# A change to a kernel

A Trainium2 kernel in raw Bass. Each change is traced through the code before it is run; then its result is given, and at the end why.

## The inputs

The reference program's inputs, by name, type and shape:

~~~text
L0_attn_x: float32 [16, 256, 128]
L0_attn_W1: float32 [128, 256]
L0_attn_b1: float32 [256]
L0_attn_W2: float32 [128, 256]
L0_attn_b2: float32 [256]
L0_attn_conv_w: float32 [256, 4]
L0_attn_conv_b: float32 [256]
L0_attn_A_log: float32 [256, 16]
L0_attn_x_proj_w: float32 [256, 96]
L0_attn_dt_proj_w: float32 [64, 256]
L0_attn_dt_proj_b: float32 [256]
L0_attn_D_skip: float32 [256]
L0_attn_Wo: float32 [256, 128]
L0_attn_bo: float32 [128]
L0_ffn_wqkv: float32 [2, 128, 1536]
L0_ffn_q_scale: float32 [2, 64]
L0_ffn_k_scale: float32 [2, 64]
L0_ffn_wo: float32 [2, 512, 128]
L0_ffn_ln_g: float32 [2, 128]
L0_ffn_ln_b: float32 [2, 128]
L0_ffn_w1: float32 [2, 128, 682]
L0_ffn_b1: float32 [2, 682]
L0_ffn_w2: float32 [2, 341, 128]
L0_ffn_b2: float32 [2, 128]
~~~

## The kernel

This version passes the check below. Parts that the changes do not touch are left out, as marked.

~~~python
import math
import numpy as np
import concourse.bass as bass
from concourse import mybir
from contextlib import ExitStack
F32 = mybir.dt.float32
BF16 = mybir.dt.bfloat16
ALU = mybir.AluOpType
ACT = mybir.ActivationFunctionType
AX = mybir.AxisListType
def below(v, k):
    return isinstance(v, int) and v < k
def build(nc, a, out):
    NSEQ, S, D = a["L0_attn_x"].shape
    CH = a["L0_attn_W1"].shape[1]
    NH = CH // 128
    NST = a["L0_attn_A_log"].shape[1]
    RANK = a["L0_attn_dt_proj_w"].shape[0]
    PAIRS = NSEQ // 2
    T = 2 * S
    NG = NST // 2
    XB = T // 128
# ... lines 23 to 25 left out
    DEPTH, _, HID = a["L0_ffn_w2"].shape[0], 0, a["L0_ffn_w2"].shape[1]
    HD = a["L0_ffn_q_scale"].shape[1]
    INNER = a["L0_ffn_wo"].shape[1]
    HEADS = INNER // HD
    HP = HEADS // 2
    NC = -(-HID // 128)
    CW = [min(128, HID - 128 * c) for c in range(NC)]
    TILES = PAIRS * XB
    ctx = ExitStack()
    with ctx:
# ... lines 36 to 42 left out
        ones_mean = sb("ones_mean", [128, 128])
        onehot_src = sb("onehot_src", [3 * BC, BC])
        onehot = sb("onehot", [3 * BC, BC, 128], BF16)
        w1 = sb("w1", [128, CH])
# ... lines 47 to 51 left out
        b1 = sb("b1", [128, NH])
# ... lines 53 to 60 left out
        xT = sb("xT", [128, NSEQ, S + 1])
        eps = sb("eps", [128, 1])
# ... lines 63 to 69 left out
        F = []
        for l in range(DEPTH):
            F.append(dict(
                wqkv=sb(f"wqkv{l}", [128, 3 * INNER]), wo=sb(f"wof{l}", [128, INNER // 128, D]),
                w1=sb(f"w1f{l}", [128, 2 * HID]), w2=sb(f"w2f{l}", [128, NC, D]),
                lg=sb(f"lg{l}", [128, 1]), lb=sb(f"lb{l}", [128, 1]), b1=sb(f"b1f{l}", [128, 2 * NC]),
# ... lines 76 to 109 left out
        pY = mps("pY", [128, NH, T])
# ... lines 111 to 113 left out
        fsb = lambda name, shape: fscope.enter_context(nc.sbuf_tensor(name, shape, F32))
# ... lines 115 to 117 left out
        hn = fsb("hn", [128, PAIRS, T])
        lin = fsb("lin", [128, T])
        lc = fsb("lc", [128, T])
        lsq = fsb("lsq", [128, T])
        lr = fsb("lr", [128, T])
        ascope = ExitStack()
        fsb = lambda name, shape: ascope.enter_context(nc.sbuf_tensor(name, shape, F32))
# ... lines 125 to 148 left out
        fsb = lambda name, shape: lscope.enter_context(nc.sbuf_tensor(name, shape, F32))
        gl = fsb("gl", [128, NC, T])
        mm_ = fsb("mm_", [128, NC, T])
# ... lines 152 to 162 left out
        pS = fps(s1, "pS", [128, 2, HP, 128])
        pV = fps(s1, "pV", [128, INNER])
# ... lines 165 to 171 stand in the diff
        pLm = fps(s1, "pLm", [128, 2, T])
        pLv = fps(s1, "pLv", [128, 2, T])
        pLt = fps(s1, "pLt", [128, 2, T])
        s1.close()
        ffn_loaded = sem("ffn_loaded")
        tabs = sem("tabs")
        x0_saved = sem("x0_saved")
        ATT_PER_LAYER = {n: TILES for n in """ht qk_ps v_ps rot sqd ssr ssl ssi ssd lnd lsd rnd addd qkd tps qk_ev mxs ptp pt_ev v_ev pvd o_ev""".split()}
        ATT_PER_LAYER |= {n: 2 * TILES for n in ("simd", "mxr", "mxd", "expd", "rsd", "pnorm")} | {"wod": PAIRS, "xud": PAIRS}
        LN_PER_STAGE = {n: PAIRS for n in "lin lmean lcent lsq lvar lrl lrstd lnorm".split()} | {"ltp": 0, "lev": 0}
        FF_PER_LAYER = {n: NC * PAIRS for n in "g u ge m o".split()} | {"x": PAIRS}
        ATT = {n: sem("att_" + n) for n in ATT_PER_LAYER}
        LNS = {n: sem("ln_" + n) for n in LN_PER_STAGE}
        FF = {n: sem("ff_" + n) for n in FF_PER_LAYER}
        b1_ps = sem("b1_ps")
        b1_done = sem("b1_done")
        def counted(per, k):
            return {n: k * v for n, v in per.items()}
# ... lines 190 to 274 left out
        FFN_LOADED = 16 * len(ffn_list)
# ... lines 276 to 284 left out
        def xs(i):
            return xT[:, bass.ds(2 * i, 2), 1:S + 1]
        def seqs(ap):
            return ap.rearrange("p (s t) -> p s t", s=2)
# ... lines 289 to 302 left out
        def _(sp):
# ... lines 304 to 312 left out
            L, L0 = LNS, counted(LN_PER_STAGE, DEPTH)
# ... lines 314 to 323 left out
        def _(pe):
# ... lines 325 to 382 left out
            def variance_rows(n):
                pe.wait_ge(sq, n + 1)
                nc.tensor.matmul(pW[:, 1, :], ones_mean[:], rsq[:], start=True, stop=True).then_inc(var_ps, 1)
            def mean_rows(n):
                pe.wait_ge(resid, n + 1)
                nc.tensor.matmul(pW[:, 0, :], ones_mean[:], rb[:], start=True, stop=True).then_inc(mean_ps, 1)
            def step(i, first, last):
                for g in range(NG):
# ... lines 391 to 428 left out
                    if g == 0 and not first:
                        sum_states(i - 1, NG - 1)
# ... lines 431 to 436 stand in the diff
                        mm.then_inc(y_init, 1)
                    if g > 0:
# ... lines 439 to 444 left out
            xdt_rows(0)
# ... lines 446 to 451 stand in the diff
            pe.wait_ge(gate_e, PAIRS)
            out_rows(PAIRS - 1)
            mean_rows(PAIRS - 1)
            variance_rows(PAIRS - 1)
# ... lines 456 to 468 stand in the diff
                rows = hn[:, bass.ds(i, 1), :].rearrange("p o t -> p (o t)")
# ... lines 470 to 481 stand in the diff
                def qk_rows(t, j):
                    pe.wait_ge(A["ht"], A0["ht"] + t + 1)
                    if not below(t, 1):
# ... lines 485 to 489 left out
                def v_rows(t, j):
                    if not below(t, 1):
                        pe.wait_ge(A["v_ev"], A0["v_ev"] + t)
                    nc.tensor.matmul(pV[:], hT[:, j, :], f["wqkv"][:, 2 * INNER:3 * INNER],
# ... lines 494 to 531 left out
                def mix(t, j):
                    pos = j % 2
                    pe.wait_ge(A["pt_ev"], A0["pt_ev"] + t + 1)
                    pe.wait_ge(A["v_ev"], A0["v_ev"] + t + 1)
                    if not below(t, 1):
                        pe.wait_ge(A["o_ev"], A0["o_ev"] + t)
                    for hp in range(HP):
                        for par in range(2):
                            hc_ = slice(HD * (2 * hp + par), HD * (2 * hp + par + 1))
                            o = pE[64 * par:64 * par + 64, 128 * hp:128 * hp + 128]
# ... lines 542 to 547 left out
                def project(i):
                    pe.wait_ge(A["o_ev"], A0["o_ev"] + XB * (i + 1))
# ... lines 550 to 570 stand in the diff
                        if not last:
                            qk_rows(t + 4, j)
# ... lines 573 to 581 stand in the diff
                        if not (last and j >= XB - 2):
                            sims(t + 2, (j + 2) % XB, 0)
                        if not first and not last:
                            if j == 1:
                                pe.wait_ge(L["lcent"], L0["lcent"] + i)
                            if j == 2:
                                pe.wait_ge(L["lrl"], L0["lrl"] + i)
                        if not (last and j >= XB - 3):
                            v_rows(t + 3, (j + 3) % XB)
                        if not (last and j >= XB - 2):
                            sims(t + 2, (j + 2) % XB, 1)
# ... lines 593 to 600 left out
                turn_qk(1, 1)
                sims(1, 1, 0)
# ... lines 603 to 615 stand in the diff
                    pe.wait_ge(L["lin"], L0["lin"] + n + 1)
                    if not below(n, 2):
                        pe.wait_ge(L["lcent"], L0["lcent"] + n - 1)
                    nc.tensor.matmul(pLm[:, q, :], ones_mean[:], lin_b[q][:], start=True, stop=True).then_inc(L["lmean"], 1)
                def variance(n, q):
                    pe.wait_ge(L["lsq"], L0["lsq"] + n + 1)
                    if not below(n, 2):
                        pe.wait_ge(L["lrl"], L0["lrl"] + n - 1)
                    nc.tensor.matmul(pLv[:, q, :], ones_mean[:], lsq_b[q][:], start=True, stop=True).then_inc(L["lvar"], 1)
                def turn(n, q):
                    pe.wait_ge(L["lnorm"], L0["lnorm"] + n + 1)
                    if not below(n, 2):
                        pe.wait_ge(L["lev"], L0["lev"] + n - 1)
                    for b in range(XB):
                        mm = nc.tensor.transpose(pLt[:, q, 128 * b:128 * b + 128], foT[q][:, 128 * b:128 * b + 128], ident[:])
                    mm.then_inc(L["ltp"], 1)
# ... lines 632 to 640 stand in the diff
            def feed(l):
                f, Q, Q0 = F[l], FF, counted(FF_PER_LAYER, l)
                def down(i, c):
                    w = CW[c]
                    pe.wait_ge(Q["m"], Q0["m"] + NC * i + c + 1)
                    if c == 0 and not below(i, 1):
                        pe.wait_ge(Q["x"], Q0["x"] + i)
                    nc.tensor.matmul(pO[:], f["w2"][0:w, c, :], mm_[0:w, c, :], start=(c == 0), stop=(c == NC - 1)).then_inc(Q["o"], 1)
                def step(i):
                    up(l, i, 0)
# ... lines 651 to 661 stand in the diff
                attention(l)
                feed(l)
                pe.wait_ge(FF["x"], PAIRS * (l + 1))
            last_norm(DEPTH)
        @block.scalar
        def _(act):
            nc.scalar.preload_act_table_set("natural_log_exp_and_others")
            act.wait_ge(consts_p, 1)
            act.wait_ge(first_loaded, FIRST_LOADED)
            def x_copy(n):
                act.wait_ge(xt_ps, n + 1)
                nc.scalar.copy(xs(n), seqs(pW[:, 0, :])).then_inc(x_t, 1)
# ... lines 674 to 680 left out
            def u_sigmoid(n, first):
                act.wait_ge(u_conv, n + 1)
                nc.scalar.activation(uacc[:], uacc[:], ACT.Exp, scale=-1.0).then_inc(sig_e, 1)
                act.wait_ge(sig_e, n + 1)
                nc.scalar.activation(uacc[:], uacc[:], ACT.Ln, bias=one[:]).then_inc(sig_l, 1)
# ... lines 686 to 689 left out
                nc.scalar.activation(u[:], uacc[:], ACT.Exp, scale=-1.0).then_inc(u_sig, 1)
# ... lines 691 to 698 left out
            def softplus(n, first):
# ... lines 700 to 708 left out
                nc.scalar.activation(sp_l[:], sp_l[:], ACT.Exp, scale=-1.0).then_inc(sp_e, 1)
# ... lines 710 to 722 left out
            def decay(n, g, k0):
# ... lines 724 to 727 left out
                for k in range(2):
                    for h in range(NH):
                        mm = nc.scalar.activation(dA[g % NDA][:, k, h, :, 1:S], delta[:, h, :, 1:S], ACT.Exp,
                                                  scale=nA[:, h, 2 * g + k:2 * g + k + 1])
# ... lines 732 to 742 left out
            def rsqrt(n):
# ... lines 744 to 748 left out
                nc.scalar.activation(rstd[:], rstd[:], ACT.Exp, scale=-0.5).then_inc(rstd_done, 1)
            def step(i, first, last):
                for g in range(NG):
                    if g + 1 < NG and g + 1 in ON_POOL:
                        c_copy(i, g + 1)
                    if g == 5 and not last:
                        softplus(i + 1, False)
                    if g + 2 < NG:
                        decay(i, g + 2, NG * i)
                    if g == 4 and not last:
                        xdt_copy(i + 1)
                        bc_copy(i + 1, False)
                    if not last:
                        if g == 0:
                            x_copy(i + 1)
                        if g == 1:
                            u_bias(i + 1, False)
                        if g == 3:
                            u_sigmoid(i + 1, False)
                    if g == 4 and not first:
                        square(i - 1)
                    if g == 6 and not first:
                        rsqrt(i - 1)
                    if g == 7:
                        if not last:
                            decay(i + 1, 0, NG * (i + 1))
                            if 0 in ON_POOL:
                                c_copy(i + 1, 0)
                        gates(i, first)
                        if not last:
                            decay(i + 1, 1, NG * (i + 1))
# ... lines 780 to 782 left out
            nc.scalar.activation(nA[:], nA[:], ACT.Exp).then_inc(a_exp, 1)
# ... lines 784 to 792 left out
            pairs(act, step)
            square(PAIRS - 1)
            rsqrt(PAIRS - 1)
# ... lines 796 to 801 stand in the diff
                def square(t):
                    act.wait_ge(A["rot"], A0["rot"] + t + 1)
                    if not below(t, 1):
                        act.wait_ge(A["ssr"], A0["ssr"] + t)
                    nc.scalar.activation(qk_sq[:], pA[:], ACT.Square).then_inc(A["sqd"], 1)
                def lengths_ln(t):
                    act.wait_ge(A["ssd"], A0["ssd"] + t + 1)
                    if not below(t, 1):
                        act.wait_ge(A["lsd"], A0["lsd"] + t)
                    nc.scalar.activation(lns[:], ssc[:], ACT.Ln).then_inc(A["lnd"], 1)
                def lengths_exp(t, j):
# ... lines 813 to 816 left out
                    nc.scalar.activation(rn[j % 2][:], lsum[:], ACT.Exp, scale=-0.5).then_inc(A["rnd"], 1)
# ... lines 818 to 823 left out
                def exps(t, j, par):
                    act.wait_ge(A["mxd"], A0["mxd"] + 2 * t + par + 1)
                    if not below(t, 1):
                        act.wait_ge(A["rsd"], A0["rsd"] + 2 * t - 1 + par)
                    for hp in range(HP):
                        h = par * HP + hp
                        mm = nc.scalar.activation(P[j % 2][:, h, :], pS[:, par, hp, :], ACT.Exp, scale=sc8[j % 2][:, h:h + 1],
                                                  bias=nb[j % 2][:, h:h + 1], accum_out=psums[:, h:h + 1])
                    mm.then_inc(A["expd"], 1)
# ... lines 833 to 849 stand in the diff
                        p_copy(t)
                        if not (last and j == XB - 1):
                            exps(t + 1, j + 1, 0)
                        if not (last and j >= XB - 2):
                            qk_copy(t + 2, j)
# ... lines 855 to 861 stand in the diff
                            square(t + 4)
                        o_copy(t, j)
# ... lines 864 to 872 stand in the diff
                square(1)
                qk_copy(0, 0)
# ... lines 875 to 879 left out
                square(2)
                lengths_ln(2)
# ... lines 882 to 890 stand in the diff
                    act.wait_ge(L["lcent"], L0["lcent"] + n + 1)
                    if not below(n, 2):
                        act.wait_ge(L["lvar"], L0["lvar"] + n - 1)
                    nc.scalar.activation(lsq_b[q][:], lc_b[q][:], ACT.Square).then_inc(L["lsq"], 1)
                def rsqrt(n, q):
                    act.wait_ge(L["lvar"], L0["lvar"] + n + 1)
                    if not below(n, 2):
                        act.wait_ge(L["lnorm"], L0["lnorm"] + n - 1)
                    nc.scalar.activation(lr_b[q][:], pLv[:, q, :], ACT.Ln, bias=eps[:]).then_inc(L["lrl"], 1)
                    act.wait_ge(L["lrl"], L0["lrl"] + n + 1)
                    nc.scalar.activation(lr_b[q][:], lr_b[q][:], ACT.Exp, scale=-0.5).then_inc(L["lrstd"], 1)
                def rows_copy(n, q, reused):
                    act.wait_ge(L["ltp"], L0["ltp"] + n + 1)
# ... lines 904 to 925 left out
            def feed(l):
                f, Q, Q0 = F[l], FF, counted(FF_PER_LAYER, l)
                act.wait_ge(b1_done, 1)
                def step(i, first):
                    for c in range(NC):
                        w = CW[c]
# ... lines 932 to 941 stand in the diff
                    nc.scalar.preload_act_table_set("natural_log_exp_and_others")
                attention(l)
                feed(l)
                act.wait_ge(FF["x"], PAIRS * (l + 1))
            nc.scalar.preload_act_table_set("natural_log_exp_and_others")
            last_norm(DEPTH)
        @block.vector
        def _(dve):
# ... lines 950 to 964 left out
            def inject(n, g, k0):
# ... lines 966 to 969 left out
                nc.vector.tensor_tensor(hb[g % NHB][:], du[:].rearrange("p (h t) -> p h t", h=NH).unsqueeze(1).to_broadcast([128, 2, NH, T]),
                                        pB[:].unsqueeze(2).to_broadcast([128, 2, NH, T]), ALU.mult).then_inc(dbu, 1)
            def recur(g, k0):
# ... lines 973 to 975 left out
                nc.vector.tensor_tensor_scan(flat, dA[g % NDA][:].rearrange("p k h s t -> p (k h s t)"), flat, 0.0,
                                             ALU.mult, ALU.add).then_inc(scan, 1)
            def product(n, g):
# ... lines 979 to 982 left out
                nc.vector.tensor_tensor(hc[g % 2][:], hb[g % NHB][:], pC[:].unsqueeze(2).to_broadcast([128, 2, NH, T]),
                                        ALU.mult).then_inc(hc_dve, 1)
# ... lines 985 to 1000 left out
            def delta_add(n, k1):
# ... lines 1002 to 1004 left out
                nc.vector.tensor_tensor(delta[:].rearrange("p h s t -> p (h s t)"), sp_m[:].rearrange("p h t -> p (h t)"),
                                        sp_l[:].rearrange("p h t -> p (h t)"), ALU.add).then_inc(delta_done, 1)
            def du_mul(n):
                dve.wait_ge(delta_done, n + 1)
                nc.vector.tensor_tensor(du[:], delta[:].rearrange("p h s t -> p (h s t)"),
                                        u[:].rearrange("p h s t -> p (h s t)"), ALU.mult).then_inc(du_done, 1)
            def step(i, first, last):
                for g in range(NG):
                    inject(i, g, NG * i)
                    if g == NG - 1 and not last:
                        delta_add(i + 1, NG * i + NG)
                    recur(g, NG * i)
                    if g == NG - 1 and not last:
                        du_mul(i + 1)
                    if g in ON_DVE:
                        product(i, g)
                    if g == 2 and not last:
                        conv(i + 1, False)
                    if not first:
                        if g == 1:
                            y_gate(i - 1, NG * i)
                        if g == 2:
                            residual(i - 1)
                        if g == 3:
                            center(i - 1)
                        if g == 7:
                            normal(i - 1)
# ... lines 1032 to 1042 left out
            nc.vector.tensor_scalar(nA[:], nA[:], -1.0, None, ALU.mult).then_inc(consts_v, 1)
            dve.wait_ge(ffn_loaded, FFN_LOADED)
            nc.vector.tensor_copy(identb[:], ident[:])
            nc.vector.tensor_copy(maskb[:], maskf[:].unsqueeze(2).to_broadcast([128, 2, 4, 128]))
            for l in range(DEPTH):
                f = F[l]
                for pos in range(2):
                    nc.vector.tensor_tensor(f["tc"][:, pos], rot_c[:, pos], f["qk_scale"][:], ALU.mult)
                    for r in range(2):
                        mm = nc.vector.tensor_tensor(f["ts"][:, pos, :, 32 * r:32 * r + 32], rot_s[:, pos, :, 32 * r:32 * r + 32],
                                                     f["qk_scale"][:, :, 32 - 32 * r:64 - 32 * r], ALU.mult)
# ... lines 1054 to 1059 stand in the diff
            center(PAIRS - 1)
# ... lines 1061 to 1075 stand in the diff
                def shift(n, j):
                    t, pos = XB * n + j, j % 2
                    if not below(t, XB):
                        dve.wait_ge(A["v_ps"], A0["v_ps"] + t - XB + 1)
                    sq_ = bass.ds(2 * n + j // 2, 1)
                    nc.vector.tensor_copy(hT[0:64, j, :], xT[0:64, sq_, 1 + 128 * pos:129 + 128 * pos].rearrange("p o t -> p (o t)"))
                    nc.vector.tensor_copy(hT[64:128, j, :], xT[64:128, sq_, 128 * pos:128 + 128 * pos].rearrange("p o t -> p (o t)")).then_inc(A["ht"], 1)
                def rotate(t, j):
                    pos = j % 2
                    dve.wait_ge(A["qk_ps"], A0["qk_ps"] + t + 1)
                    if not below(t, 2):
# ... lines 1087 to 1094 left out
                def lengths(t):
                    dve.wait_ge(A["sqd"], A0["sqd"] + t + 1)
                    nc.vector.tensor_reduce(ss[:], qk_sq[:].rearrange("p c (h d) -> p (c h) d", d=HD), AX.X, ALU.add).then_inc(A["ssr"], 1)
# ... lines 1098 to 1104 left out
                    nc.vector.scalar_tensor_tensor(out=ssc[:, 1, :], in0=ss[:], scalar=LEN_MIN, in1=ssi[:],
                                                   op0=ALU.max, op1=ALU.mult).then_inc(A["ssd"], 1)
                def log_sum(t):
# ... lines 1108 to 1110 left out
                    nc.vector.tensor_tensor(lsum[:], lns[:, 0, :], lns[:, 1, :], ALU.add).then_inc(A["lsd"], 1)
                def scales(t, j):
                    dve.wait_ge(A["rnd"], A0["rnd"] + t + 1)
                    nc.vector.tensor_scalar(sc8[j % 2][:].rearrange("p (c h) -> p c h", c=2),
                                            rn[j % 2][:, 0:HEADS].rearrange("p (h c) -> p c h", c=2), 8.0, None, ALU.mult).then_inc(A["mxs"], 1)
                def maxima(t, j, par):
# ... lines 1117 to 1121 left out
                    nc.vector.scalar_tensor_tensor(out=nb[j % 2][:, hs], in0=mx[:, hs], scalar=-1.0, in1=sc8[j % 2][:, hs],
                                                   op0=ALU.mult, op1=ALU.mult).then_inc(A["mxd"], 1)
                def v_copy(t, j):
                    dve.wait_ge(A["v_ps"], A0["v_ps"] + t + 1)
                    nc.vector.tensor_copy(V[j][:], pV[:])
                    if j % 2:
                        mm = nc.vector.tensor_copy(Vm[j][0:64, :], pV[0:64, :])
                    else:
                        mm = nc.vector.tensor_copy(Vm[j + 1][64:128, :], pV[64:128, :])
                    mm.then_inc(A["v_ev"], 1)
                def inverse(t, par):
                    dve.wait_ge(A["expd"], A0["expd"] + 2 * t + par + 1)
                    if not below(t, 1):
                        dve.wait_ge(A["pnorm"], A0["pnorm"] + 2 * t - 1 + par)
                    hs = slice(HP * par, HP * par + HP)
                    nc.vector.reciprocal(rs[:, hs], psums[:, hs]).then_inc(A["rsd"], 1)
# ... lines 1138 to 1161 stand in the diff
                            v_copy(t + 2, (j + 2) % XB)
                        if not (last and j >= XB - 3):
                            lengths(t + 3)
                        if j == 0 and not first:
                            add_x(i - 1)
# ... lines 1167 to 1173 stand in the diff
                            log_sum(t + 3)
                        if not (last and j >= XB - 2):
                            scales(t + 2, j)
                        if not last and j < XB - 1:
                            shift(i + 1, j + 1)
                        if not (last and j >= XB - 2):
                            maxima(t + 2, j, 0)
                        if not (last and j == XB - 1):
                            inverse(t + 1, 1)
                        if not (last and j >= XB - 2):
                            maxima(t + 2, j, 1)
# ... lines 1185 to 1204 left out
                maxima(1, 1, 1)
                rotate(3, 3)
# ... lines 1207 to 1217 stand in the diff
                    if not below(n, 2):
                        dve.wait_ge(L["lcent"], L0["lcent"] + n - 1)
                    nc.vector.tensor_tensor(seqs(lin_b[q][:]), xs(n), x0T[:, bass.ds(2 * n, 2), :], ALU.add).then_inc(L["lin"], 1)
                def center(n, q):
                    dve.wait_ge(L["lmean"], L0["lmean"] + n + 1)
                    if not below(n, 2):
                        dve.wait_ge(L["lnorm"], L0["lnorm"] + n - 1)
                        dve.wait_ge(L["lsq"], L0["lsq"] + n - 1)
                    nc.vector.tensor_tensor(lc_b[q][:], lin_b[q][:], pLm[:, q, :], ALU.subtract).then_inc(L["lcent"], 1)
                def normal(n, q):
                    dve.wait_ge(L["lrstd"], L0["lrstd"] + n + 1)
                    if not below(n, 2):
                        dve.wait_ge(L["ltp"], L0["ltp"] + n - 1)
                    nc.vector.tensor_tensor(foT[q][:], lc_b[q][:], lr_b[q][:], ALU.mult).then_inc(L["lnorm"], 1)
# ... lines 1232 to 1240 left out
                with dve.Fori(1, PAIRS // 2 - 1) as i:
# ... lines 1242 to 1245 left out
                    add_in(2 * i + 3, 1)
                    normal(2 * i + 1, 1)
# ... lines 1248 to 1254 stand in the diff
                    dve.wait_ge(Q["ge"], Q0["ge"] + NC * i + c + 1)
# ... lines 1256 to 1262 stand in the diff
                    nc.vector.scalar_tensor_tensor(out=xs(n), in0=seqs(pO[:]), scalar=f["b2"][:, 0:1], in1=xs(n),
                                                   op0=ALU.add, op1=ALU.add).then_inc(Q["x"], 1)
                def step(i, first):
                    gated(i, 0)
                    if not first:
# ... lines 1268 to 1281 stand in the diff
        def _(pool):
            nc.gpsimd.memset(ones_mean[:], 1.0 / D)
            nc.gpsimd.memset(eps[:], EPS)
            nc.gpsimd.memset(one[:], 1.0)
            nc.gpsimd.memset(xT[:, :, 0:1], 0.0)
# ... lines 1287 to 1290 left out
            def hold():
                nc.gpsimd.tensor_tensor(held[:], one[:], one[:], ALU.mult)
            def split(n):
                pool.wait_ge(bc_f_done, n + 1)
                hold()
                nc.gpsimd.tensor_scalar(bc_t[:], bc_f[:], third[:, 0:1], 0.0, ALU.mult, ALU.add).then_inc(part, 1)
                pool.wait_ge(part, 3 * n + 1)
                nc.gpsimd.tensor_tensor(bc_r[:], bc_f[:], bc_t[:], ALU.subtract).then_inc(part, 1)
                pool.wait_ge(part, 3 * n + 2)
                hold()
                nc.gpsimd.tensor_scalar(bc_t[:], bc_r[:], third[:, 1:2], 0.0, ALU.mult, ALU.add).then_inc(part, 1)
            def split_end(n, k1):
# ... lines 1303 to 1305 left out
                nc.gpsimd.tensor_tensor(bc_s[:], bc_r[:], bc_t[:], ALU.subtract).then_inc(bc_split, 1)
            def readout(n, g):
# ... lines 1308 to 1312 left out
                nc.gpsimd.tensor_tensor(hc[g % 2][:], hb[g % NHB][:], csb[:, g % 2, :, :].unsqueeze(2).to_broadcast([128, 2, NH, T]),
                                        ALU.mult).then_inc(hc_pool, 1)
            def step(i, first, last):
                for g in range(NG):
                    readout(i, g)
                    if g == NG - 3 and not last:
                        split(i + 1)
                    if g == NG - 2 and not last:
                        split_end(i + 1, NG * i + NG)
# ... lines 1322 to 1326 left out
            def attention(l):
                A, A0 = ATT, counted(ATT_PER_LAYER, l)
                def rotated(t, j):
                    pool.wait_ge(A["rot"], A0["rot"] + t + 1)
                    if not below(t, 2):
                        pool.wait_ge(A["tps"], A0["tps"] + t - 1)
                    nc.gpsimd.tensor_tensor(qk[j % 2][:], t1[j % 2][:], t2[j % 2][:], ALU.add).then_inc(A["addd"], 1)
                def unit_k(t, j):
                    pool.wait_ge(A["addd"], A0["addd"] + t + 1)
                    pool.wait_ge(A["rnd"], A0["rnd"] + t + 1)
                    kk = qk[j % 2][:, 1, :].rearrange("p (h d) -> p h d", d=HD)
                    nc.gpsimd.tensor_tensor(kk, kk, rn[j % 2][:, HEADS:2 * HEADS].unsqueeze(2).to_broadcast([128, HEADS, HD]),
                                            ALU.mult).then_inc(A["qkd"], 1)
                def normalise(t, j, par):
                    pool.wait_ge(A["rsd"], A0["rsd"] + 2 * t + par + 1)
                    hs = slice(HP * par, HP * par + HP)
                    nc.gpsimd.tensor_tensor(P[j % 2][:, hs], P[j % 2][:, hs], rs[:, hs].unsqueeze(2).to_broadcast([128, HP, 128]),
                                            ALU.mult).then_inc(A["pnorm"], 1)
                def step(i, first, last):
                    for j in range(XB):
                        t = XB * i + j
                        if not (last and j == XB - 1):
                            normalise(t + 1, j + 1, 0)
                            normalise(t + 1, j + 1, 1)
                        if not (last and j >= XB - 3):
                            unit_k(t + 3, j + 1)
                        if not last:
                            rotated(t + 4, j)
                for j in range(2):
                    rotated(j, j)
                    unit_k(j, j)
                rotated(2, 2)
                for par in range(2):
                    normalise(0, 0, par)
                unit_k(2, 2)
                rotated(3, 3)
                pairs(pool, step)
# ... lines 1364 to 1371 left out
def constants():
# ... lines 1373 to 1379 left out
    scale = np.tile(base[None, :] ** power[:, None], (1, 2)).astype(np.float32)
# ... lines 1381 to 1385 left out
    own, before = np.where(c <= r, 0.0, -1e30), np.where(c >= r, 0.0, -1e30)
# ... lines 1387 to 1421 left out
~~~

## The check

Each version is built for the chip and then run in the instruction-level simulator with its race detector on. The run must end, and the outputs must be finite and agree with the reference within bounds. A version can fail by a data race, a semaphore race, a deadlock, NaN or inf, wrong values, a read of memory that it has not written, or a refusal by the build. The simulator fills memory that was never written with NaN and refuses most reads of bytes that still belong to an earlier tile. The race detector takes semaphore waits and drains, with what follows from them, as order. Queue order serves between TensorE's matmuls and transposes, except in the row-tile case below; on another engine it does not order a compute instruction's write after an earlier compute instruction's read, whatever the distance. It also counts as data races, when nothing orders them, two engines on one PSUM bank and 32-partition quadrant, reads included; two matmuls from different row tiles of one tiling mode into one bank and quadrant; and two Pool instructions in which different Q7 cores both read or both write the same 16 partitions, the cores being counted from each operand's start partition. A wait on an engine's compute instruction covers its earlier compute instructions. Most reads of SBUF or PSUM bytes last written under another tensor's name are refused, padding included.

## Change 1, to the kernel above

~~~diff
--- before.py
+++ after.py
@@ -165,7 +165,10 @@
         pE = fps(s1, "pE", [128, T])
         s1.close()
         pGU = fps(s1, "pGU", [128, NC, 2, T])
-        pG, pU = pGU[:, :, 0, :], pGU[:, :, 1, :]
+        def pG(w, c):
+            return pGU[0:w, (0, 2, 1)[c], 0, :]
+        def pU(w, c):
+            return pGU[0:w, (0, 2, 1)[c], 1, :]
         fps(s1, "of_pV", [128, T])
         pO = fps(s1, "pO", [128, T])
         s1.close()
@@ -431,6 +434,8 @@
                     if g == 1:
                         if not first:
                             pe.wait_ge(yg_done, i)
+                        else:
+                            pe.wait_ge(b1_done, 1)
                         for h in range(NH):
                             mm = nc.tensor.matmul(pY[:, h, :], diagD[:, h, :], u[:, h, :, :].rearrange("p s t -> p (s t)"),
                                                   start=True, stop=False, skip_group_check=True)
@@ -446,6 +451,14 @@
             bc_rows(0)
             pe.wait_ge(bc_f_done, 1)
             dt_rows(0)
+            pe.wait_ge(ffn_loaded, FFN_LOADED)
+            for l in range(DEPTH):
+                for c in range(2 * NC):
+                    w = CW[c % NC]
+                    c0 = 128 * (c % NC) + HID * (c // NC)
+                    k = 2 * NC * l + c
+                    mm = nc.tensor.matmul(pY[0:w, 0, k:k + 1], F[l]["w1"][:, c0:c0 + w], F[l]["lb"][:], start=True, stop=True)
+            mm.then_inc(b1_ps, 1)
             b_rows(0, 0, 0)
             pairs(pe, step)
             sum_states(PAIRS - 1, NG - 1)
@@ -456,13 +469,6 @@
             pe.wait_ge(x_done, PAIRS)
             pe.wait_ge(ffn_loaded, FFN_LOADED)
             pe.wait_ge(tabs, 1)
-            for l in range(DEPTH):
-                for c in range(2 * NC):
-                    w = CW[c % NC]
-                    c0 = 128 * (c % NC) + HID * (c // NC)
-                    k = 2 * NC * l + c
-                    mm = nc.tensor.matmul(pE[0:w, k:k + 1], F[l]["w1"][:, c0:c0 + w], F[l]["lb"][:], start=True, stop=True)
-            mm.then_inc(b1_ps, 1)
             def up(l, i, c):
                 f, Q, Q0 = F[l], FF, counted(FF_PER_LAYER, l)
                 w = CW[c]
@@ -470,12 +476,22 @@
                 pe.wait_ge(LNS["lnorm"], PAIRS * l + i + 1)
                 if not below(i, 1):
                     pe.wait_ge(Q["ge"], Q0["ge"] + NC * i + c - NC + 1)
-                nc.tensor.matmul(pG[0:w, c, :], f["w1"][:, HID + 128 * c:HID + 128 * c + w], rows, start=True,
+                nc.tensor.matmul(pG(w, c), f["w1"][:, HID + 128 * c:HID + 128 * c + w], rows, start=True,
                                  stop=True).then_inc(Q["g"], 1)
                 if not below(i, 1):
                     pe.wait_ge(Q["m"], Q0["m"] + NC * i + c - NC + 1)
-                nc.tensor.matmul(pU[0:w, c, :], f["w1"][:, 128 * c:128 * c + w], rows, start=True,
+                nc.tensor.matmul(pU(w, c), f["w1"][:, 128 * c:128 * c + w], rows, start=True,
                                  stop=True).then_inc(Q["u"], 1)
+            def mean(l, n, vs):
+                A, A0, L, L0 = ATT, counted(ATT_PER_LAYER, l), LNS, counted(LN_PER_STAGE, l)
+                pe.wait_ge(L["lin"], L0["lin"] + n + 1)
+                pe.wait_ge(A["v_ev"], A0["v_ev"] + vs)
+                nc.tensor.matmul(pV[:], ones_mean[:], lin[:], start=True, stop=True).then_inc(L["lmean"], 1)
+            def variance(l, n, vs):
+                A, A0, L, L0 = ATT, counted(ATT_PER_LAYER, l), LNS, counted(LN_PER_STAGE, l)
+                pe.wait_ge(L["lsq"], L0["lsq"] + n + 1)
+                pe.wait_ge(A["v_ev"], A0["v_ev"] + vs)
+                nc.tensor.matmul(pV[:], ones_mean[:], lsq[:], start=True, stop=True).then_inc(L["lvar"], 1)
             def attention(l):
                 A, A0, f = ATT, counted(ATT_PER_LAYER, l), F[l]
                 L, L0 = LNS, counted(LN_PER_STAGE, l)
@@ -550,21 +566,13 @@
                     for c in range(HP):
                         mm = nc.tensor.matmul(pE[:], f["wo"][:, c, :], oT[:, c, :], start=(c == 0), stop=(c == HP - 1))
                     mm.then_inc(A["wod"], 1)
-                def mean(n, vs):
-                    pe.wait_ge(L["lin"], L0["lin"] + n + 1)
-                    pe.wait_ge(A["v_ev"], A0["v_ev"] + vs)
-                    nc.tensor.matmul(pV[:], ones_mean[:], lin[:], start=True, stop=True).then_inc(L["lmean"], 1)
-                def variance(n, vs):
-                    pe.wait_ge(L["lsq"], L0["lsq"] + n + 1)
-                    pe.wait_ge(A["v_ev"], A0["v_ev"] + vs)
-                    nc.tensor.matmul(pV[:], ones_mean[:], lsq[:], start=True, stop=True).then_inc(L["lvar"], 1)
                 def step(i, first, last):
                     for j in range(XB):
                         t = XB * i + j
                         if last and j == XB - 1:
                             up(l, 0, 0)
                             pe.wait_ge(A["expd"], A0["expd"] + 2 * TILES)
-                            up(l, 0, 2)
+                            up(l, 0, 1)
                         turn_p(t, j)
                         if j == 0 and not first:
                             project(i - 1)
@@ -573,9 +581,9 @@
                         if not (last and j >= XB - 2):
                             turn_qk(t + 2, (j + 2) % XB)
                         if j == 1 and not first:
-                            mean(i - 1, t + 3)
+                            mean(l, i - 1, t + 3)
                         if j == 2 and not first:
-                            variance(i - 1, TILES if last else t + 3)
+                            variance(l, i - 1, TILES if last else t + 3)
                         if j == 0 and not first:
                             pe.wait_ge(A["xud"], A0["xud"] + i)
                         mix(t, j)
@@ -603,13 +611,10 @@
                 v_rows(2, 2)
                 sims(1, 1, 1)
                 qk_rows(3, 3)
-                if l == 0:
-                    pe.wait_ge(b1_done, 1)
                 pairs(pe, step)
                 project(PAIRS - 1)
-                mean(PAIRS - 1, TILES)
-                up(l, 0, 1)
-                variance(PAIRS - 1, TILES)
+                up(l, 0, 2)
+                mean(l, PAIRS - 1, TILES)
             def last_norm(k):
                 L, L0 = LNS, counted(LN_PER_STAGE, k)
                 def mean(n, q):
@@ -632,9 +637,9 @@
                 def stage(n, q, first, last):
                     if not last:
                         mean(n + 1, 1 - q)
+                    variance(n, q)
                     if not first:
                         turn(n - 1, 1 - q)
-                    variance(n, q)
                 mean(0, 0)
                 skewed(pe, stage)
                 turn(PAIRS - 1, 1)
@@ -651,11 +656,14 @@
                     down(i - 1, NC - 1)
                     up(l, i, 1)
                     down(i, 0)
+                    if below(i, 2):
+                        variance(l, PAIRS - 1, TILES)
                     up(l, i, 2)
                     down(i, 1)
                 down(0, 0)
                 down(0, 1)
-                with pe.Fori(1, PAIRS) as i:
+                step(1)
+                with pe.Fori(2, PAIRS) as i:
                     step(i)
                 down(PAIRS - 1, NC - 1)
             for l in range(DEPTH):
@@ -796,6 +804,20 @@
             act.wait_ge(x_done, PAIRS)
             act.wait_ge(ffn_loaded, FFN_LOADED)
             nc.scalar.copy(x0T[:], xT[:, :, 1:S + 1]).then_inc(x0_saved, 1)
+            def norm_square(l, n):
+                L, L0 = LNS, counted(LN_PER_STAGE, l)
+                act.wait_ge(L["lcent"], L0["lcent"] + n + 1)
+                nc.scalar.activation(lsq[:], lc[:], ACT.Square).then_inc(L["lsq"], 1)
+            def norm_ln(l, n):
+                L, L0 = LNS, counted(LN_PER_STAGE, l)
+                act.wait_ge(L["lvar"], L0["lvar"] + n + 1)
+                if not below(n, 1):
+                    act.wait_ge(L["lnorm"], L0["lnorm"] + n)
+                nc.scalar.activation(lr[:], pV[:], ACT.Ln, bias=eps[:]).then_inc(L["lrl"], 1)
+            def norm_exp(l, n):
+                L, L0 = LNS, counted(LN_PER_STAGE, l)
+                act.wait_ge(L["lrl"], L0["lrl"] + n + 1)
+                nc.scalar.activation(lr[:], lr[:], ACT.Exp, scale=-0.5).then_inc(L["lrstd"], 1)
             def attention(l):
                 A, A0 = ATT, counted(ATT_PER_LAYER, l)
                 L, L0 = LNS, counted(LN_PER_STAGE, l)
@@ -833,17 +855,6 @@
                 def o_copy(t, j):
                     act.wait_ge(A["pvd"], A0["pvd"] + t + 1)
                     nc.scalar.copy(oT[:, :, 128 * j:128 * j + 128], pE[:].rearrange("p (h q) -> p h q", h=HP)).then_inc(A["o_ev"], 1)
-                def norm_square(n):
-                    act.wait_ge(L["lcent"], L0["lcent"] + n + 1)
-                    nc.scalar.activation(lsq[:], lc[:], ACT.Square).then_inc(L["lsq"], 1)
-                def norm_ln(n):
-                    act.wait_ge(L["lvar"], L0["lvar"] + n + 1)
-                    if not below(n, 1):
-                        act.wait_ge(L["lnorm"], L0["lnorm"] + n)
-                    nc.scalar.activation(lr[:], pV[:], ACT.Ln, bias=eps[:]).then_inc(L["lrl"], 1)
-                def norm_exp(n):
-                    act.wait_ge(L["lrl"], L0["lrl"] + n + 1)
-                    nc.scalar.activation(lr[:], lr[:], ACT.Exp, scale=-0.5).then_inc(L["lrstd"], 1)
                 def step(i, first, last):
                     for j in range(XB):
                         t = XB * i + j
@@ -855,7 +866,7 @@
                         if not (last and j >= XB - 3):
                             lengths_ln(t + 3)
                         if j == 2 and not first:
-                            norm_ln(i - 1)
+                            norm_ln(l, i - 1)
                         if not (last and j == XB - 1):
                             exps(t + 1, j + 1, 1)
                         if not last:
@@ -864,9 +875,9 @@
                         if not (last and j >= XB - 3):
                             lengths_exp(t + 3, j + 3)
                         if j == 1 and not first:
-                            norm_square(i - 1)
+                            norm_square(l, i - 1)
                         if j == 2 and not first:
-                            norm_exp(i - 1)
+                            norm_exp(l, i - 1)
                 square(0)
                 lengths_ln(0)
                 lengths_exp(0, 0)
@@ -882,9 +893,6 @@
                 lengths_exp(2, 2)
                 square(3)
                 pairs(act, step)
-                norm_square(PAIRS - 1)
-                norm_ln(PAIRS - 1)
-                norm_exp(PAIRS - 1)
             def last_norm(k):
                 L, L0 = LNS, counted(LN_PER_STAGE, k)
                 def square(n, q):
@@ -932,10 +940,17 @@
                         act.wait_ge(Q["g"], Q0["g"] + NC * i + c + 1)
                         if not first:
                             act.wait_ge(Q["m"], Q0["m"] + NC * i + c - NC + 1)
-                        nc.scalar.activation(gl[0:w, c, :], pG[0:w, c, :], ACT.Gelu,
+                        nc.scalar.activation(gl[0:w, c, :], pG(w, c), ACT.Gelu,
                                              bias=f["b1"][0:w, NC + c:NC + c + 1]).then_inc(Q["ge"], 1)
+                nc.scalar.preload_act_table_set("gelu_and_others")
                 step(0, True)
-                with act.Fori(1, PAIRS) as i:
+                norm_square(l, PAIRS - 1)
+                step(1, False)
+                nc.scalar.preload_act_table_set("natural_log_exp_and_others")
+                norm_ln(l, PAIRS - 1)
+                norm_exp(l, PAIRS - 1)
+                nc.scalar.preload_act_table_set("gelu_and_others")
+                with act.Fori(2, PAIRS) as i:
                     step(i, False)
             for l in range(DEPTH):
                 if l:
@@ -1054,6 +1069,15 @@
             mm.then_inc(tabs, 1)
             delta_add(0, None)
             du_mul(0)
+            dve.wait_ge(b1_ps, 1)
+            for l in range(DEPTH):
+                b = F[l]["b1"]
+                for c in (0, NC):
+                    k, e = 2 * NC * l + c, c + NC - 1
+                    nc.vector.tensor_tensor(b[:, c:e], b[:, c:e], pY[:, 0, k:k + NC - 1], ALU.add)
+                    mm = nc.vector.tensor_tensor(b[0:CW[-1], e:e + 1], b[0:CW[-1], e:e + 1],
+                                                 pY[0:CW[-1], 0, k + NC - 1:k + NC], ALU.add)
+            mm.then_inc(b1_done, 1)
             pairs(dve, step)
             y_gate(PAIRS - 1, NG * PAIRS)
             residual(PAIRS - 1)
@@ -1061,15 +1085,20 @@
             normal(PAIRS - 1)
             dve.wait_ge(x_done, PAIRS)
             dve.wait_ge(tabs, 1)
-            dve.wait_ge(b1_ps, 1)
-            for l in range(DEPTH):
-                b = F[l]["b1"]
-                for c in (0, NC):
-                    k, e = 2 * NC * l + c, c + NC - 1
-                    nc.vector.tensor_tensor(b[:, c:e], b[:, c:e], pE[:, k:k + NC - 1], ALU.add)
-                    mm = nc.vector.tensor_tensor(b[0:CW[-1], e:e + 1], b[0:CW[-1], e:e + 1],
-                                                 pE[0:CW[-1], k + NC - 1:k + NC], ALU.add)
-            mm.then_inc(b1_done, 1)
+            def norm_in(l, n):
+                L = LNS
+                nc.vector.tensor_copy(seqs(lin[:])[0:64], xs(n)[0:64])
+                nc.vector.tensor_copy(seqs(lin[:])[64:128], xT[64:128, bass.ds(2 * n, 2), 0:S]).then_inc(L["lin"], 1)
+            def norm_center(l, n):
+                L, L0 = LNS, counted(LN_PER_STAGE, l)
+                dve.wait_ge(L["lmean"], L0["lmean"] + n + 1)
+                nc.vector.tensor_tensor(lc[:], lin[:], pV[:], ALU.subtract).then_inc(L["lcent"], 1)
+            def norm_out(l, n):
+                L, L0 = LNS, counted(LN_PER_STAGE, l)
+                dve.wait_ge(L["lrstd"], L0["lrstd"] + n + 1)
+                nc.vector.scalar_tensor_tensor(out=hn[:, bass.ds(n, 1), :].rearrange("p o t -> p (o t)"), in0=lc[:],
+                                               scalar=F[l]["lg"][:, 0:1], in1=lr[:], op0=ALU.mult, op1=ALU.mult
+                                               ).then_inc(L["lnorm"], 1)
             def attention(l):
                 A, A0, f = ATT, counted(ATT_PER_LAYER, l), F[l]
                 L, L0 = LNS, counted(LN_PER_STAGE, l)
@@ -1138,24 +1167,13 @@
                 def add_x(n):
                     dve.wait_ge(A["wod"], A0["wod"] + n + 1)
                     nc.vector.tensor_tensor(xs(n), seqs(pE[:]), xs(n), ALU.add).then_inc(A["xud"], 1)
-                def norm_in(n):
-                    nc.vector.tensor_copy(seqs(lin[:])[0:64], xs(n)[0:64])
-                    nc.vector.tensor_copy(seqs(lin[:])[64:128], xT[64:128, bass.ds(2 * n, 2), 0:S]).then_inc(L["lin"], 1)
-                def norm_center(n):
-                    dve.wait_ge(L["lmean"], L0["lmean"] + n + 1)
-                    nc.vector.tensor_tensor(lc[:], lin[:], pV[:], ALU.subtract).then_inc(L["lcent"], 1)
-                def norm_out(n):
-                    dve.wait_ge(L["lrstd"], L0["lrstd"] + n + 1)
-                    nc.vector.scalar_tensor_tensor(out=hn[:, bass.ds(n, 1), :].rearrange("p o t -> p (o t)"), in0=lc[:],
-                                                   scalar=f["lg"][:, 0:1], in1=lr[:], op0=ALU.mult, op1=ALU.mult
-                                                   ).then_inc(L["lnorm"], 1)
                 def step(i, first, last):
                     for j in range(XB):
                         t = XB * i + j
                         if j == 1 and not first:
-                            norm_in(i - 1)
+                            norm_in(l, i - 1)
                         if j == 3 and not first:
-                            norm_out(i - 1)
+                            norm_out(l, i - 1)
                         if j == 0 and not last:
                             shift(i + 1, 0)
                         if not (last and j >= XB - 2):
@@ -1167,7 +1185,7 @@
                         if not last:
                             rotate(t + 4, j)
                         if j == 1 and not first:
-                            norm_center(i - 1)
+                            norm_center(l, i - 1)
                         if not (last and j == XB - 1):
                             inverse(t + 1, 0)
                         if not (last and j >= XB - 3):
@@ -1207,11 +1225,7 @@
                 if l == 0:
                     dve.wait_ge(x0_saved, 1)
                 pairs(dve, step)
-                add_x(PAIRS - 1)
-                dve.wait_ge(A["xud"], A0["xud"] + PAIRS)
-                norm_in(PAIRS - 1)
-                norm_center(PAIRS - 1)
-                norm_out(PAIRS - 1)
+                return lambda: add_x(PAIRS - 1)
             def last_norm(k):
                 L, L0 = LNS, counted(LN_PER_STAGE, k)
                 def add_in(n, q):
@@ -1248,7 +1262,7 @@
                 center(PAIRS - 1, 1)
                 normal(PAIRS - 2, 0)
                 normal(PAIRS - 1, 1)
-            def feed(l):
+            def feed(l, attention_add):
                 f, Q, Q0 = F[l], FF, counted(FF_PER_LAYER, l)
                 def gated(i, c):
                     w = CW[c]
@@ -1256,7 +1270,7 @@
                     dve.wait_ge(Q["u"], Q0["u"] + NC * i + c + 1)
                     if not below(i, 1):
                         dve.wait_ge(Q["o"], Q0["o"] + NC * i + c - NC + 1)
-                    nc.vector.scalar_tensor_tensor(out=mm_[0:w, c, :], in0=pU[0:w, c, :], scalar=f["b1"][0:w, c:c + 1],
+                    nc.vector.scalar_tensor_tensor(out=mm_[0:w, c, :], in0=pU(w, c), scalar=f["b1"][0:w, c:c + 1],
                                                    in1=gl[0:w, c, :], op0=ALU.add, op1=ALU.mult).then_inc(Q["m"], 1)
                 def add_x(n):
                     dve.wait_ge(Q["o"], Q0["o"] + NC * (n + 1))
@@ -1268,14 +1282,21 @@
                         add_x(i - 1)
                     gated(i, 1)
                     gated(i, 2)
-                step(0, True)
-                with dve.Fori(1, PAIRS) as i:
+                gated(0, 0)
+                attention_add()
+                dve.wait_ge(ATT["xud"], PAIRS * (l + 1))
+                norm_in(l, PAIRS - 1)
+                norm_center(l, PAIRS - 1)
+                gated(0, 1)
+                gated(0, 2)
+                step(1, False)
+                step(2, False)
+                norm_out(l, PAIRS - 1)
+                with dve.Fori(3, PAIRS) as i:
                     step(i, False)
                 add_x(PAIRS - 1)
             for l in range(DEPTH):
-                attention(l)
-                dve.wait_ge(LNS["lnorm"], PAIRS * (l + 1))
-                feed(l)
+                feed(l, attention(l))
                 dve.wait_ge(FF["x"], PAIRS * (l + 1))
             last_norm(DEPTH)
         @block.gpsimd
~~~

### Trace

1. Hunks in order.
- pG, pU become functions: chunk c uses pGU slot (0, 2, 1)[c].
- PE prologue: `b1_done` wait at the first g == 1; the b1 matmuls move from pE to pY[0:w, 0, k:k+1].
- `up` uses the functions; PE `mean` and `variance` become block level with l.
- Last attention step: up(l, 0, 1) replaces up(l, 0, 2). Tail: project, up(l, 0, 2), mean; the last variance goes to feed.
- PE last_norm: variance before turn. PE feed: step(1) is peeled and holds variance.
- ACT: norm helpers hoisted; last square, Ln and Exp go into feed, with table preloads.
- DVE: b1 adds move to the prologue; norm helpers hoisted; the last add_x, norm_in, norm_center and norm_out interleave with feed; the `lnorm` wait is dropped.

2. PSUM map. T = 128·XB and pos = j % 2 with XB = 4 give T = 512. pV[:] takes a product with lin [128, T], so INNER = 512. HD = 64 (halves of 64 partitions in `mix`), so HP = 4. pS is 1024 fp32, two banks; pV and pE are one each. pGU is 3·2·2 KiB, six banks, followed by of_pV and pO. If the left-out declarations fill four banks ahead of pS, then pS = 4-5, pV = 6, pE = 7, pGU = 0-5 and pO = 7. New chunks: c=0 in banks 0-1, c=1 in 4-5, c=2 in 2-3. The old issue order 0, 2, 1 hit the same banks at nearly the same places.

3. Is up(l, 0, 1) into banks 4-5 safe? Readers of pS are the exps and, in left-out lines, the maxima that feed `mxd`. `pe.wait_ge(A["expd"], A0["expd"] + 2 * TILES)` stands before it, and no sims runs at last j = 3. That closes it, and the g counts are now 1, 2, 3 for c = 0, 1, 2, as ACT's `Q["g"] + c + 1` wants. This matters because Gelu now starts earlier.

4. up(l, 0, 2) into banks 2-3 no longer follows mean. Does something still read there? It follows `project`, which waits `o_ev` for all tiles. o_copy is on ACT behind p_copy and qk_copy, and a wait on an engine's compute instruction covers its earlier compute instructions. Those transposed copies are the likely tenants of 2-3; the declarations are left out.

5. Bank 7: pO is pE's bank, and m = 1 now comes before attention_add on DVE. Could down(0, 0), which waits only m ≥ 1, overwrite pE before the add? PE issues mean first, with `pe.wait_ge(L["lin"], L0["lin"] + n + 1)`, n = PAIRS-1. norm_in follows `dve.wait_ge(ATT["xud"], PAIRS * (l + 1))`, hence the read of pE has ended. Closed by PE's own queue: down(0, 0) cannot pass that wait. The skill's PSUM page makes colliding access an error, and there is no overlap here.

6. Bank 6. mean(PAIRS-1) writes pV: the earlier reader norm_ln(PAIRS-2) precedes lrstd, awaited by norm_out(PAIRS-2), which precedes lin. variance in step(1) waits lsq, which follows lcent, so norm_center has read pV. norm_ln waits lvar. The next layer's v_rows comes after FF["x"]. Nothing writes under the name of_pV in the printed lines.

7. SBUF norm rows. lin is rewritten after norm_center(PAIRS-2), whose lcent leads to the lrstd DVE awaited. lc is rewritten after lmean, itself after lin, which covers norm_out's read on DVE. lsq is rewritten after lcent PAIRS, reached through PE's mean, behind variance(PAIRS-2). lr: norm_ln waits lnorm PAIRS·l + PAIRS-1. All are ordered by semaphores rather than queue order.

8. Deadlock, by hand.
- Last tile: ACT finishes o_copy, then needs g ≥ 1, already issued; ge = 1. DVE gated(0,0) gives m = 1.
- PE project gives wod, up(0,2) gives g = 3, mean waits lin. DVE adds, norm_in, and waits lmean; PE supplies it. No cycle.
- ACT reaches ge = 3, then norm_square awaits lcent: supplied. DVE gated(0,1), (0,2): m = 3. PE down(0,0), down(0,1).
- PE step(1): up(1,0) needs ge ≥ 1, m ≥ 1; down(0,2) needs m 3. ACT g ≥ 4 gives ge 4; DVE gated(1,0) needs o ≥ 1, m = 4; add_x(0) needs o ≥ 3. down(1,0) needs x ≥ 1. variance needs lsq, issued before ACT's step(1). up(1,2) then gives g = 6.
- ACT norm_ln, norm_exp; then the loop from 2. DVE step(2) needs ge 7, behind norm_exp, with PE's step(2) not needing lnorm PAIRS while PAIRS > 3. norm_out then waits lrstd, available.
- Middle trip i, and last: up(PAIRS-1, ·) waits lnorm PAIRS·(l+1), supplied after DVE step(2). last_norm's `Fori(1, PAIRS // 2 - 1)` indicates an even PAIRS above 4, so it holds.

9. `below(i, 2)` is true only for the integer 1; a loop register gives False, so variance runs once per layer. lvar, lsq, lrl, lrstd and lnorm still total PAIRS per layer, so the bases L0 hold.

10. b1 in pY. PE waits ffn_loaded in the prologue; DVE already waited on it before delta_add(0), so loading does not depend on the pairs. Each start clears bits over the bank, not data, per the skill's PSUM page, so the one-column results survive. DVE waits b1_ps, reads one PSUM operand per add (legal), and increments b1_done. PE waits b1_done at first g == 1, before y_init overwrites pY. DVE's later reads of f["b1"] follow ge, and ACT waited b1_done. Any earlier prologue use of pY would be in left-out lines. Rows beyond CW[-1] are not read for the last chunk.

11. gl and mm_ come from lscope, possibly over attention's ascope. Do the earlier writes strike live buffers? When ACT writes gl c=0, it has waited pvd for all tiles, so P, V, the transposes and statistics are spent; only oT, read by project, remains. gl c=2 waits g ≥ 3, after project. Thus only gl c=0, 1 and mm_ c=0 against oT could race. The addresses stand in left-out lines, so no overlap is shown and this stays an uncertainty.

12. variance(n) waits lsq n+1 and lrl n-1; neither follows turn(n-1) in printed lines. ACT's stage order is left out: a rows_copy(n-1) ahead of square(n) would form a cycle, but nothing printed shows it. Bank pairs pLv and pLt are distinct.

13. Tables: gelu preload stands before Gelu, the exp/ln set before Ln and Exp, gelu again before the loop. Square runs under the Gelu set; the skill's activation page says a load is put before every activation that needs one. Names: mean and variance in attention and feed resolve to the block level; last_norm's are local. `attention(l)` is evaluated before feed's body.

14. No fault follows from the printed lines. The riskiest new access is down(0, 0) into bank 7 after gated(0, 0) precedes attention_add; mean's `lin` wait closes it. Remaining doubt is gl over oT and ACT's stage order in last_norm. The forecast is a pass.

Verdict before the run: it passes the check (chance of passing: 73 in 100).

### Result

The version passed the check.

## Why change 1 passed

A near version read memory that it had not written, or went out of bounds:

~~~text
RuntimeError: Attempt to read data for psum tensor pGU (id: 10) accessed memory that's potentially conflicting with
  - pT (line 116, 
~~~

From that version to this one:

~~~diff
--- before.py
+++ after.py
@@ -166,5 +166,8 @@
         s1.close()
         pGU = fps(s1, "pGU", [128, NC, 2, T])
-        pG, pU = pGU[:, :, 0, :], pGU[:, :, 1, :]
+        def pG(w, c):
+            return pGU[0:w, (0, 2, 1)[c], 0, :]
+        def pU(w, c):
+            return pGU[0:w, (0, 2, 1)[c], 1, :]
         fps(s1, "of_pV", [128, T])
         pO = fps(s1, "pO", [128, T])
@@ -474,9 +477,9 @@
                 if not below(i, 1):
                     pe.wait_ge(Q["ge"], Q0["ge"] + NC * i + c - NC + 1)
-                nc.tensor.matmul(pG[0:w, c, :], f["w1"][:, HID + 128 * c:HID + 128 * c + w], rows, start=True,
+                nc.tensor.matmul(pG(w, c), f["w1"][:, HID + 128 * c:HID + 128 * c + w], rows, start=True,
                                  stop=True).then_inc(Q["g"], 1)
                 if not below(i, 1):
                     pe.wait_ge(Q["m"], Q0["m"] + NC * i + c - NC + 1)
-                nc.tensor.matmul(pU[0:w, c, :], f["w1"][:, 128 * c:128 * c + w], rows, start=True,
+                nc.tensor.matmul(pU(w, c), f["w1"][:, 128 * c:128 * c + w], rows, start=True,
                                  stop=True).then_inc(Q["u"], 1)
             def mean(l, n, vs):
@@ -570,5 +573,5 @@
                             up(l, 0, 0)
                             pe.wait_ge(A["expd"], A0["expd"] + 2 * TILES)
-                            up(l, 0, 2)
+                            up(l, 0, 1)
                         turn_p(t, j)
                         if j == 0 and not first:
@@ -611,5 +614,5 @@
                 pairs(pe, step)
                 project(PAIRS - 1)
-                up(l, 0, 1)
+                up(l, 0, 2)
                 mean(l, PAIRS - 1, TILES)
             def last_norm(k):
@@ -938,5 +941,5 @@
                         if not first:
                             act.wait_ge(Q["m"], Q0["m"] + NC * i + c - NC + 1)
-                        nc.scalar.activation(gl[0:w, c, :], pG[0:w, c, :], ACT.Gelu,
+                        nc.scalar.activation(gl[0:w, c, :], pG(w, c), ACT.Gelu,
                                              bias=f["b1"][0:w, NC + c:NC + c + 1]).then_inc(Q["ge"], 1)
                 nc.scalar.preload_act_table_set("gelu_and_others")
@@ -1268,5 +1271,5 @@
                     if not below(i, 1):
                         dve.wait_ge(Q["o"], Q0["o"] + NC * i + c - NC + 1)
-                    nc.vector.scalar_tensor_tensor(out=mm_[0:w, c, :], in0=pU[0:w, c, :], scalar=f["b1"][0:w, c:c + 1],
+                    nc.vector.scalar_tensor_tensor(out=mm_[0:w, c, :], in0=pU(w, c), scalar=f["b1"][0:w, c:c + 1],
                                                    in1=gl[0:w, c, :], op0=ALU.add, op1=ALU.mult).then_inc(Q["m"], 1)
                 def add_x(n):
~~~

The easiest place to break is the first Gelu pass. ACT's `step(0, True)` takes c = 0, 1, 2 and waits only `Q["g"], Q0["g"] + NC * i + c + 1`, so counter value c + 1 must mean that chunk c is written. PE now issues `up(l, 0, 0)`, `up(l, 0, 1)`, `up(l, 0, 2)`, which gives g = 1, 2, 3 for c = 0, 1, 2. DVE's wait on `Q["u"]` has the same form.

The near version issued 0, 2, 1. There g = 2 stood for chunk 2, while ACT at c = 1 read `pG[0:w, c, :]`, written only by the `up(l, 0, 1)` behind `project`. The bytes were then still pT's, as the message says of pGU. The message does not name the reader, but DVE's `gated(0, 1)` stands behind `norm_center`, whose `lmean` wait PE meets only after `up(l, 0, 1)`, so this Gelu is the one printed read of chunk 1 that can come too early.

The kernel before the change also issued 0, 2, 1, but ACT first ran `norm_ln(PAIRS - 1)`, which waits for the variance issued behind `up(l, 0, 1)`, and DVE waited for all `lnorm`. The change moves the first behind ACT's `step(1, False)` and drops the second. The map `(0, 2, 1)[c]` lets the issue order follow c while each issue position keeps its old PSUM slot, so slot 1, the late one, is still filled behind `project`. The rule is the message's: most reads of another tensor's bytes are refused, this one among them.

On a chip. No chip run of this version is shown, and a pass in the simulator leaves that open.

The trace in hindsight. The forecast was right. Step 3 decided it: "the g counts are now 1, 2, 3 for c = 0, 1, 2", with the reason that Gelu starts earlier. It did not say that norm_ln's wait had covered the old order. Steps 2, 4, 11 and 12 rested on left-out lines: the bank numbers, the tenants of banks 2-3, gl over oT and ACT's stage order in last_norm. The pass settles the last two for the simulator. The near message shows that pT shares bytes with pGU; it does not print the bank numbers.

To carry over. When a change removes a wait that covered several increments of one counter, check that producers raise it in the order in which the consumer's thresholds assume. If the issue order is changed to fit, check that each buffer slot is still filled no earlier than its old tenant allows.
